# A change to a kernel

A Trainium2 kernel in raw Bass. Each change is traced through the code before it is run; then its result is given, and at the end why.

## The inputs

The reference program's inputs, by name, type and shape:

~~~text
x: float32 [64, 64, 128]
cond_1024: float32 [64, 128]
ctx_1024: float32 [64, 64, 128]
L0_xcond_W_attn: float32 [64, 256]
L0_xcond_b_attn: float32 [64]
L0_xcond_W_comb: float32 [128, 256]
L0_xcond_b_comb: float32 [128]
L0_xcond_W_ih: float32 [128, 128]
L0_xcond_b_ih: float32 [128]
L0_xcond_W_hh: float32 [128, 128]
L0_xcond_b_hh: float32 [128]
L0_xcond_W_out: float32 [128, 128]
L0_xcond_b_out: float32 [128]
L0_ffn_w_router: float32 [128, 16]
L0_ffn_w_fc: float32 [16, 128, 64]
L0_ffn_w_gate: float32 [16, 128, 64]
L0_ffn_w_proj: float32 [16, 64, 128]
L1_xcond_q_mu: float32 [1, 1, 128]
L1_xcond_q_logsig: float32 [1, 1, 128]
L1_xcond_lnkv_g: float32 [128]
L1_xcond_lnkv_b: float32 [128]
L1_xcond_lnq_g: float32 [128]
L1_xcond_lnq_b: float32 [128]
L1_xcond_lnm_g: float32 [128]
L1_xcond_lnm_b: float32 [128]
L1_xcond_lnp_g: float32 [128]
L1_xcond_lnp_b: float32 [128]
L1_xcond_wk: float32 [128, 128]
L1_xcond_bk: float32 [128]
L1_xcond_wv: float32 [128, 128]
L1_xcond_bv: float32 [128]
L1_xcond_wq: float32 [128, 128]
L1_xcond_bq: float32 [128]
L1_xcond_wu: float32 [128, 128]
L1_xcond_bu: float32 [128]
L1_xcond_w1: float32 [128, 128]
L1_xcond_b1: float32 [128]
L1_xcond_w2: float32 [128, 128]
L1_xcond_b2: float32 [128]
L1_ffn_router_w: float32 [8, 128]
L1_ffn_w_gate: float32 [8, 256, 128]
L1_ffn_w_up: float32 [8, 256, 128]
L1_ffn_w_down: float32 [8, 128, 256]
~~~

## The kernel

This version passes the check below. Parts that the changes do not touch are left out, as marked.

~~~python
from contextlib import ExitStack
import concourse.bass as bass
from concourse import mybir
F32 = mybir.dt.float32
# ... lines 5 to 10 stand in the diff
NB, NS, C = 64, 64, 128
P = 128
NT = NB * NS // P
TPG = 4
NG = NT // TPG
BG = NB // 2
E0, H0, CAP = 16, 64, 8
E1, F1 = 8, 256
FC = F1 // P
# ... lines 20 to 24 left out
HIGH12 = 0xFFFFF000
SQ = ["WcxT", "WcaT", "WihT", "WhhT", "WoT", "wk", "wvT", "wu", "wq", "w1", "w2"]
# ... lines 27 to 34 left out
class Chain:
    def __init__(self, eng, sem):
        self.eng, self.sem, self.done, self.n, self.at = eng, sem, 0, 0, 0
    def do(self, ins):
        ins.then_inc(self.sem, 1)
        self.n += 1
        return ins
    def sync(self):
        self.eng.wait_ge(self.sem, self.at + self.n if isinstance(self.at, int) else self.at + self.n)
    def sync_apart(self):
        wait_apart(self.eng, self.sem, self.at + self.n)
    def apart(self, ins):
        self.do(ins)
        self.sync_apart()
    def __call__(self, ins):
        self.do(ins)
        self.sync()
    def loop(self, turn, per_turn):
        self.outer = (self.at, self.n)
        base = self.n + (self.at if isinstance(self.at, int) else 0)
        self.at = turn * per_turn + base if isinstance(self.at, int) else self.at + turn * per_turn + self.n
        self.n = 0
    def end(self, turns, per_turn):
        assert self.n == per_turn, (self.n, per_turn)
        self.at, n = self.outer
        self.n = n + turns * per_turn
def program(nc, d, out):
    ctx = ExitStack()
# ... lines 63 to 75 stand in the diff
        cen = R1[:, :].rearrange("p (j c) -> p j c", j=NT)
        xhat = R23[:, 0:NT * C].rearrange("p (j c) -> p j c", j=NT)
        cenh = R23[:, NT * C:].rearrange("p (j c) -> p j c", j=NT)
        xhT = R45[:, 0:NT * C].rearrange("p (t b) -> p t b", t=NS)
        EWf = R45[:, NT * C:].rearrange("p (j c) -> p j c", j=NT)
        XL = R45[:, NT * C:].rearrange("p (t l) -> p t l", t=NS)
        EWp = [W1B[:, i * NT * C // 2:(i + 1) * NT * C // 2].bitcast(BF16).rearrange("p (j c) -> p j c", j=NT)
# ... lines 83 to 88 stand in the diff
        kT = R1[:, :]
        V = R7[:, :].rearrange("p (j c) -> p j c", j=NT)
# ... lines 91 to 98 stand in the diff
        wsq = sb("wsq", [P, len(SQ), C])
        wat = sb("wat", [P, 2, NS])
        wr0 = sb("wr0", [P, E0])
        wr1 = sb("wr1", [P, E1])
        cols = sb("cols", [P, len(COLS)])
        rows = sb("rows", [P, len(ROWS), C])
        battn = sb("battn", [NB, NS])
        h0T = sb("h0T", [P, NB])
        W = {n: wsq[:, i, :] for i, n in enumerate(SQ)}
        COL = {n: cols[:, i:i + 1] for i, n in enumerate(COLS)}
        ROW = {n: rows[:, i, :] for i, n in enumerate(ROWS)}
# ... lines 110 to 116 left out
        parity = sb("parity", [BG, 2, NS])
        b_h = sb("b_h", [P, 1])
# ... lines 119 to 122 left out
        a16 = sb("a16", [P, NT, 16])
        a8 = sb("a8", [P, NT, 8])
        a4 = sb("a4", [P, NT, 4])
        a2 = sb("a2", [P, NT, 2])
        acc4 = sb("acc4", [P, NT, 4])
        tok = sb("tok", [P, 20, NT])
        (mean, var, std, rstd, rh, rl, rlo, ta, tb, tc, td, te, tf, stopped, keep, inv, sh, sl) = (
            tok[:, i, :] for i in range(18))
        cl = sb("cl", [P, C])
        er = sb("er", [P, C])
# ... lines 133 to 138 stand in the diff
            [sb(f"{n}{g}", [BG] + more) for g in range(2)] for n, more in (
                ("expd", [NS]), ("spread", [2, NS]), ("nmax", [1]), ("esum", [1]), ("rsum", [1])))
        ring = [[sb(f"ring{i}{u}", [P, 512]) for u in range(2)] for i in range(5)]
        vst = [sb(f"vst{u}", [P, TPG, C + 1]) for u in range(2)]
        zero4 = sb("zero4", [P, TPG])
# ... lines 144 to 149 left out
        rsa = sb("rsa", [P, NT])
        nma = sb("nma", [P, NT])
        lg, pb, oh1, oh2, tmpE = (R7[:, i * NT * E0:(i + 1) * NT * E0].rearrange("p (j e) -> p j e", e=E0)
                                  for i in range(5))
        cw = R7[:, 5 * NT * E0:5 * NT * E0 + NT * E1].rearrange("p (j e) -> p j e", e=E1)
        rt = sb("rt", [P, 12, NT])
        (m1, m2, i1, i2, sd1, sd2, sc1, sc2, ra, rb, rc, rd) = (rt[:, i, :] for i in range(12))
        s_x, s_ctx, s_w, s_l0, s_l1, s_cond, s_ctxk, s_out = (
# ... lines 158 to 160 left out
        s_dve, s_pool, s_act, s_pe = (sem(n) for n in ("dve_own", "pool_own", "act_own", "pe_own"))
# ... lines 162 to 164 left out
        def S(name):
            if name not in names:
                names[name] = sem(name)
            return names[name]
        def ds(start, size):
            return slice(start, start + size) if isinstance(start, int) else bass.ds(start, size)
        def one(buf, j):
            return buf[:, j, :] if isinstance(j, int) else buf[:, bass.ds(j, 1), :].rearrange("p a c -> p (a c)")
        def bc(ap, n):
            return ap.unsqueeze(2).to_broadcast([ap.shape[0], ap.shape[1], n])
# ... lines 175 to 180 left out
        def outs(u, i):
            return R1[:, (2 * u + i) * 512:(2 * u + i + 1) * 512]
        def upd_ps(q):
            return bank[6 + q // 2][:, q % 2 * (C + 1):(q % 2 + 1) * (C + 1)]
        def prime(eng, *counts, lead=2):
            for name in counts:
                eng.drain().then_inc(S(name), lead)
        def after(eng, name, k, lead=2):
            wait_apart(eng, S(name), k + 1 + lead)
        def steps(eng, own, stages, marks, peel=2):
            def step(n):
                for fn, lag in stages:
                    if 0 <= n - lag < NG:
                        fn(n - lag, (n - lag) % 2)
            for n in range(peel):
                step(n)
            first = peel // 2
            with eng.Fori(first, NG // 2) as t:
                own.loop(t - first, marks)
                for u in range(2):
                    for fn, lag in stages:
                        fn(t * 2 + (u - lag), (u - lag) % 2)
                own.end(NG // 2 - first, marks)
            for n in range(NG, NG + peel):
                step(n)
# ... lines 206 to 213 left out
        def ln_stats(dve, own, mark, w, k, n, u, src):
            for q in range(TPG):
                own.do(dve.bn_stats(bn6[w][u][:, q], one(src, n * TPG + q)))
            own.sync_apart()
            after(dve, mark + "_rstd", k - 2)
            for q in range(TPG):
                last = dve.bn_aggr(mv[w][u][:, q], bn6[w][u][:, q])
            last.then_inc(S(mark + "_stats"), 1)
        def ln_rstd(pool, own, mark, w, k, n, u):
            after(pool, mark + "_stats", k)
            own(pool.tensor_scalar(ve[w][u][:], mv[w][u][:, :, 1], EPS, None, ALU.add))
            own(pool.tensor_tensor(rs[w][u][:], ve[w][u][:], mhalf[:], ALU.pow))
            own(pool.tensor_tensor(nm[w][u][:], mv[w][u][:, :, 0], rs[w][u][:], ALU.mult))
            own(pool.tensor_copy(group(rsa, n), rs[w][u][:]))
            pool.tensor_tensor(group(nma, n), zero4[:], nm[w][u][:], ALU.subtract).then_inc(S(mark + "_rstd"), 1)
        def ln_scale(act, mark, k, n, u, src, dst):
            after(act, mark + "_rstd", k)
            after(act, mark + "_turned", k - 2)
            for q in range(TPG):
                j = n * TPG + q
                last = act.activation(dst[:, q * C:(q + 1) * C], one(src, j), ACT.Identity,
                                      bias=nma[:, ds(j, 1)], scale=rsa[:, ds(j, 1)])
            last.then_inc(S(mark + "_z"), 1)
        def ln_turn(pe, mark, k, n, u, src, ps):
            after(pe, mark + "_z", k)
            after(pe, mark + "_zT", k - 2)
            for q in range(TPG):
                last = pe.transpose(ps[:, q * C:(q + 1) * C], src[:, q * C:(q + 1) * C], ident[:])
            last.then_inc(S(mark + "_turned"), 1)
        def pool_rest(pool, own):
            prime(pool, "a_rstd", "hidden_staged")
            def stage_hidden(n, u):
                after(pool, "y", n - 2)
                pool.tensor_copy(ring[0][u][:].rearrange("p (b t) -> p b t", t=NS), HT[:, ds(n * 8, 8), :])\
                    .then_inc(S("hidden_staged"), 1)
            steps(pool, own, [(stage_hidden, 0), (lambda n, u: ln_rstd(pool, own, "a", 0, n, n, u), 1)], 8)
# ... lines 250 to 253 left out
            prime(pool, "outs_staged")
            def stage_outs(n, u):
                after(pool, "outs_turned", n - 2)
                pool.tensor_copy(ring[3][u][:].rearrange("p (b e s) -> p e b s", b=4, e=E0),
                                 OT[:, :, ds(n * 8, 4), :]).then_inc(S("outs_staged"), 1)
            steps(pool, own, [(stage_outs, 0)], 0)
            phase_end(pool, 7)
            prime(pool, "kv_rstd")
            steps(pool, own, [(lambda n, u: ln_rstd(pool, own, "kv", 0, n, n, u), 0)], 8)
            own(pool.memset(V[:, :, C:C + 1], 1.0))
            phase_end(pool, 8)
            prime(pool, "noise_rstd")
# ... lines 266 to 268 left out
            steps(pool, own, [(lambda n, u: ln_rstd(pool, own, "noise", 0, n, n, u), 0), (condition, 0)], 8)
            phase_end(pool, 9)
            prime(pool, "q_rstd", "k_staged", "v_staged", "m_rstd", "p_rstd", "sums_staged")
            for it in range(ITERS):
                def k_of(n, it=it):
                    return n + it * NG
                def stage_k(n, u):
                    after(pool, "attn_logits", k_of(n - 2))
                    pool.tensor_copy(ring[3][u][:], kT[:, ds(n * 512, 512)]).then_inc(S("k_staged"), 1)
# ... lines 278 to 280 left out
                steps(pool, own, [(lambda n, u: ln_rstd(pool, own, "q", 0, k_of(n), n, u), 0), (stage_k, 1),
                                  (stage_v, 2)], 8, peel=4)
                phase_end(pool, 10 + 2 * it)
                def stage_sums(n, u):
                    after(pool, "mlp_added", k_of(n - 2))
                    pool.tensor_tensor(tile4(3, u), group(slots, n), group(condb, n), ALU.add)\
                        .then_inc(S("sums_staged"), 1)
                steps(pool, own, [(lambda n, u: ln_rstd(pool, own, "m", 0, k_of(n), n, u), 0), (stage_sums, 1),
# ... lines 289 to 298 stand in the diff
            tt, tsc, stt = dve.tensor_tensor, dve.tensor_scalar, dve.scalar_tensor_tensor
            L, pr_, h1_, h2_, t_ = (b[:, :, 0:e] for b in (lg, pb, oh1, oh2, tmpE))
            idx = iotaE[:, 0:e].unsqueeze(1).to_broadcast([P, NT, e])
            own(dve.tensor_reduce(ra, L, AX_X, ALU.max))
            tt(pr_, L, bc(ra, e), ALU.subtract).then_inc(S("route_shifted"), 1)
# ... lines 304 to 315 left out
        def dve_rest(dve, own):
            tt, tsc, stt = dve.tensor_tensor, dve.tensor_scalar, dve.scalar_tensor_tensor
            prime(dve, "a_stats", "logits_kept")
            def add_output(n, u):
                after(dve, "y", n)
                for q in range(TPG):
                    j = n * TPG + q
                    own.do(stt(one(X, j), bank[u][:, q * C:(q + 1) * C], keep[:, ds(j, 1)], one(X, j),
                               ALU.mult, ALU.add))
                own.sync_apart()
                ln_stats(dve, own, "a", 0, n, n, u, X)
            def keep_logits(k, n, u, e):
                after(dve, "router", k)
                dve.tensor_copy(group(lg, n)[:, :, 0:e], bank[4 + u][:, 0:TPG * e].rearrange("p (q e) -> p q e", e=e))\
                    .then_inc(S("logits_kept"), 1)
            steps(dve, own, [(add_output, 0), (lambda n, u: keep_logits(n, n, u, E0), 2)], 16)
# ... lines 332 to 334 left out
            for k, (oh, i, sd, sc) in enumerate(((oh1, i1, sd1, sc1), (oh2, i2, sd2, sc2))):
                ps = bank[k][:].rearrange("p (j e) -> p j e", e=E0)
                dve.wait_ge(S("counted"), k + 1)
                own(tt(tmpE, ps, oh, ALU.mult))
                own(dve.tensor_reduce(ra, tmpE, AX_X, ALU.add))
                own(tsc(ra, ra, -1.0, None, ALU.add))
                own.do(tsc(rb, ra, float(CAP), None, ALU.is_lt))
                own(tsc(rc, ra, float(CAP - 1), None, ALU.min))
                own(stt(sc, i, float(CAP), rc, ALU.mult, ALU.add))
                own(tsc(sc, sc, 100.0 * CAP, None, ALU.add))
                own(stt(sd, sc, 1.0, rb, ALU.add, ALU.mult))
                own(tsc(sd, sd, -1.0, None, ALU.add))
            phase_end(dve, 4)
            prime(dve, "places", "placed_hi")
            def places(n, u):
                after(dve, "dispatched", n - 2)
                for q in range(TPG):
                    j = n * TPG + q
                    own.do(tsc(ring[2][u][:, q * C:(q + 1) * C], iota[:], sd1[:, ds(j, 1)], None, ALU.is_equal))
                own.sync()
                for q in range(TPG):
                    j = n * TPG + q
                    cs = slice(q * C, (q + 1) * C)
                    last = stt(ring[1][u][:, cs], iota[:], sd2[:, ds(j, 1)], ring[2][u][:, cs], ALU.is_equal, ALU.add)
                last.then_inc(S("places"), 1)
            def keep_hi(n, u):
                after(dve, "dispatched", n)
                dve.tensor_copy(BT[:, :, ds(n * 8 + 4, 4), :],
                                bank[2 * u + 1][:].rearrange("p (b e s) -> p e b s", b=4, e=E0))\
                    .then_inc(S("placed_hi"), 1)
            steps(dve, own, [(places, 0), (keep_hi, 1)], 8)
# ... lines 366 to 377 left out
            prime(dve, "weights", "x_added")
            def weights(n, u):
                after(dve, "weights_turned", n - 2)
                for q in range(TPG):
                    j = n * TPG + q
                    cs = slice(q * C, (q + 1) * C)
                    own.do(tsc(ring[0][u][:, cs], iota[:], sc1[:, ds(j, 1)], m1[:, ds(j, 1)], ALU.is_equal, ALU.mult))
                    own.do(tsc(ring[1][u][:, cs], iota[:], sc2[:, ds(j, 1)], m2[:, ds(j, 1)], ALU.is_equal, ALU.mult))
                own.sync()
                tt(ring[0][u][:], ring[0][u][:], ring[1][u][:], ALU.add).then_inc(S("weights"), 1)
            def add_collected(n, u):
                after(dve, "collected", n)
                tt(group(X, n), group(X, n), bank4(6 + u), ALU.add).then_inc(S("x_added"), 1)
            steps(dve, own, [(weights, 0), (add_collected, 2)], 16)
            phase_end(dve, 7)
            prime(dve, "kv_stats", "v_kept")
            for i, (sem_, dst, bk) in enumerate((("wvu", wvu[:], bank[6][:, 0:C]), ("bvu", bvu[:], bank[7][:, 0:C]))):
# ... lines 395 to 403 left out
            steps(dve, own, [(lambda n, u: ln_stats(dve, own, "kv", 0, n, n, u, ctxk), 0), (keep_v, 2)], 8)
            phase_end(dve, 8)
            prime(dve, "noise_stats", "noise_turned")
            def begin_slots(n, u):
# ... lines 408 to 414 stand in the diff
                def k_of(n, it=it):
                    return n + it * NG
                def attn_max(n, u):
                    after(dve, "attn_logits", k_of(n))
                    own(dve.tensor_reduce(ta4[u][:], bank[4 + u][:, 0:TPG * NS].rearrange("p (q s) -> p q s", s=NS),
                                          AX_X, ALU.max))
                    tsc(mx[u][:], ta4[u][:], -SCALE, None, ALU.mult).then_inc(S("attn_max"), 1)
                def attn(n, u):
                    after(dve, "attn_exp", k_of(n))
                    own(dve.reciprocal(tb4[u][:], sm[u][:]))
                    for q in range(TPG):
                        cs = slice(q * NS, (q + 1) * NS)
                        last = tsc(ring[4][u][:, cs], ring[4][u][:, cs], tb4[u][:, q:q + 1], EPS_ATTN, ALU.mult, ALU.add)
                    last.then_inc(S("attn"), 1)
                def update(n, u):
                    after(dve, "updated", k_of(n))
                    for q in range(TPG):
                        own.do(dve.reciprocal(tc4[u][:, q:q + 1], upd_ps(q)[:, C:C + 1]))
                    own.sync()
                    for q in range(TPG):
                        s_ = one(slots, n * TPG + q)
                        last = own.do(stt(s_, upd_ps(q)[:, 0:C], tc4[u][:, q:q + 1], s_, ALU.mult, ALU.add))
                    own.sync()
                    dve.nop().then_inc(S("updated_kept"), 1)
                steps(dve, own, [(lambda n, u: ln_stats(dve, own, "q", 0, k_of(n), n, u, slots), 0),
                                 (update, 4), (attn_max, 2), (attn, 3)], 28, peel=4)
                phase_end(dve, 10 + 2 * it)
                def add_mlp(n, u):
# ... lines 443 to 445 left out
                    after(dve, "mlp_added", k_of(n))
                    ln_stats(dve, own, "p", 1, k_of(n), n, u, slots)
                def affine(n, u):
                    after(dve, "p_z", k_of(n))
# ... lines 450 to 463 stand in the diff
            own(dve.reciprocal(rb, ra))
            own.do(tt(m1, m1, rb, ALU.mult))
            own(tt(m2, m2, rb, ALU.mult))
            own.do(tt(oh1[:, :, 0:E1], oh1[:, :, 0:E1], bc(m1, E1), ALU.mult))
            own(tt(oh2[:, :, 0:E1], oh2[:, :, 0:E1], bc(m2, E1), ALU.mult))
            own(tt(cw, oh1[:, :, 0:E1], oh2[:, :, 0:E1], ALU.add))
            phase_end(dve, 16)
            prime(dve, "y_added")
            prime(dve, "prod", lead=2 * FC)
            units = E1 * FC
            def add_expert(n, e):
                after(dve, "ffn_y", n * E1 + e)
                own.sync()
                for q in range(TPG):
                    j = n * TPG + q
                    own.do(stt(one(X, j), bank[6 + e % 2][:, q * C:(q + 1) * C], one(cw, j)[:, e:e + 1], one(X, j),
# ... lines 480 to 482 left out
            with dve.Fori(0, NG) as n:
                own.loop(n, E1 * TPG)
                for e in range(E1):
                    for f in range(FC):
                        k = e * FC + f
                        after(dve, "ffn_up", n * units + k)
                        after(dve, "ffn_silu", n * units + k)
                        after(dve, "ffn_y", n * E1 + (e - 2))
# ... lines 491 to 493 left out
                add_expert(n, E1 - 1)
                own.end(NG, E1 * TPG)
            phase_end(dve, 17)
        def act_rest(act, own):
            prime(act, "a_z", "a_zT")
            def keep_zT(mark, k, n, u, src, dst, g=None, b=None, free=None):
                after(act, mark + "_turned", k)
                after(act, free, k - 2)
                if g is None:
                    act.activation(dst, src, ACT.Copy).then_inc(S(mark + "_zT"), 1)
                else:
                    act.activation(dst, src, ACT.Identity, bias=b, scale=g).then_inc(S(mark + "_zT"), 1)
            steps(act, own, [(lambda n, u: keep_zT("a", n, n, u, bank[2 + u][:], ring[2][u][:], free="router"), 2),
                             (lambda n, u: ln_scale(act, "a", n, n, u, X, ring[1][u]), 1)], 0)
# ... lines 508 to 511 left out
            prime(act, "rows_scaled", "placed_lo")
            def scale_rows(n, u):
                after(act, "dispatched", n - 2)
                for q in range(TPG):
                    j = n * TPG + q
                    last = act.activation(ring[0][u][:, q * C:(q + 1) * C], one(X, j), ACT.Identity,
                                          bias=nma[:, ds(j, 1)], scale=rsa[:, ds(j, 1)])
                last.then_inc(S("rows_scaled"), 1)
            def keep_lo(n, u):
                after(act, "dispatched", n)
                act.activation(BT[:, :, ds(n * 8, 4), :], bank[2 * u][:].rearrange("p (b e s) -> p e b s", b=4, e=E0),
                               ACT.Copy).then_inc(S("placed_lo"), 1)
            steps(act, own, [(scale_rows, 0), (keep_lo, 1)], 0)
# ... lines 525 to 537 left out
            def weights_T(n, u):
                after(act, "weights_turned", n)
                after(act, "collected", n - 2)
                act.activation(ring[2][u][:], bank[u][:], ACT.Copy).then_inc(S("weights_T"), 1)
            def outs_kept(n, u):
                after(act, "outs_turned", n)
                act.activation(outs(u, 0), bank[2 + u][:], ACT.Copy).then_inc(S("outs_lo"), 1)
                act.activation(outs(u, 1), bank[4 + u][:], ACT.Copy).then_inc(S("outs_hi"), 1)
            def stage_hi(n, u):
                after(act, "outs_turned", n - 2)
                act.activation(ring[4][u][:].rearrange("p (b e s) -> p e b s", b=4, e=E0),
                               OT[:, :, ds(n * 8 + 4, 4), :], ACT.Copy).then_inc(S("outs_staged_hi"), 1)
# ... lines 550 to 565 left out
            steps(act, own, [(lambda n, u: ln_scale(act, "noise", n, n, u, X, ring[0][u]), 0)], 0)
            phase_end(act, 9)
            prime(act, "q_z", "q_zT", "q_kept", "attn_exp", "m_z", "m_zT", "gelu", "p_z")
            for it in range(ITERS):
                def k_of(n, it=it):
                    return n + it * NG
                def keep_q(n, u):
                    after(act, "q", k_of(n))
                    after(act, "attn_logits", k_of(n - 2))
                    act.activation(ring[2][u][:], bank[2 + u][:], ACT.Identity, bias=COL["bq"]).then_inc(S("q_kept"), 1)
# ... lines 576 to 591 left out
                def gelu(n, u):
                    after(act, "mlp_hidden", k_of(n))
                    after(act, "mlp", k_of(n - 2))
                    act.activation(ring[2][u][:], bank[2 + u][:], ACT.Gelu, bias=COL["b1"]).then_inc(S("gelu"), 1)
# ... lines 596 to 608 left out
            act.activation(pb[:, :, 0:E1], pb[:, :, 0:E1], ACT.Exp).then_inc(S("route_exp"), 1)
# ... lines 610 to 621 left out
        def pe_rest(pe, own):
            mm = pe.matmul
            prime(pe, "y", "a_turned", "router")
            def hidden_out(n, u):
                after(pe, "hidden_staged", n)
                after(pe, "a_stats", n - 2)
                for q in range(TPG):
                    ps = bank[u][:, q * C:(q + 1) * C]
# ... lines 630 to 643 left out
            mm(bank[0][:], tri[:], rows1, start=True, stop=True).then_inc(S("counted"), 1)
            mm(bank[1][:], tri[:], rows2, start=True, stop=False)
            mm(bank[1][:], blk[:], rows1, start=False, stop=True).then_inc(S("counted"), 1)
# ... lines 647 to 712 left out
            mm(bank[6][:, 0:C], W["wvT"], W["wu"], start=True, stop=True).then_inc(S("folded"), 1)
            mm(bank[7][:, 0:C], bvb[:], W["wu"], start=True, stop=True).then_inc(S("folded"), 1)
            pe.wait_ge(S("folded_kept"), 2)
            prime(pe, "kv_turned", "k", "v")
            def keys_values(n, u):
                after(pe, "kv_zT", n)
                after(pe, "k_kept", n - 2)
                mm(bank[2 + u][:], W["wk"], ring[1][u][:], start=True, stop=True).then_inc(S("k"), 1)
                after(pe, "v_kept", n - 2)
                for q in range(TPG):
                    last = mm(bank[4 + u][:, q * C:(q + 1) * C], ring[1][u][:, q * C:(q + 1) * C], wvu[:],
                              start=True, stop=True)
                last.then_inc(S("v"), 1)
            steps(pe, own, [(keys_values, 1), (lambda n, u: ln_turn(pe, "kv", n, n, u, ring[0][u], bank[u]), 0)], 0)
            phase_end(pe, 8)
            phase_end(pe, 9)
            prime(pe, "q_turned", "q", "attn_logits", "updated", "m_turned", "mlp_hidden", "mlp")
            for it in range(ITERS):
                def k_of(n, it=it):
                    return n + it * NG
                def queries(n, u):
                    after(pe, "q_zT", k_of(n))
                    after(pe, "q_kept", k_of(n - 2))
                    mm(bank[2 + u][:], W["wq"], ring[1][u][:], start=True, stop=True).then_inc(S("q"), 1)
                def attn_logits(n, u):
# ... lines 738 to 740 left out
                    for b in range(2 * TPG):
                        q, r = b // 2, b % 2
                        cs = slice(b * NS, (b + 1) * NS)
                        last = mm(bank[4 + u][r * NS:(r + 1) * NS, q * NS:(q + 1) * NS], ring[3][u][:, cs],
                                  ring[2][u][:, cs], start=True, stop=True)
                    last.then_inc(S("attn_logits"), 1)
                def updates(n, u):
# ... lines 748 to 750 left out
                    for b in range(2 * TPG):
                        q, r = b // 2, b % 2
                        rs_ = slice(r * NS, (r + 1) * NS)
                        last = mm(upd_ps(q)[rs_, :], ring[4][u][rs_, q * NS:(q + 1) * NS], vst[u][rs_, q, :],
                                  start=True, stop=True)
                    last.then_inc(S("updated"), 1)
                steps(pe, own, [(attn_logits, 2), (queries, 1), (updates, 3),
                                (lambda n, u: ln_turn(pe, "q", k_of(n), n, u, ring[0][u], bank[u]), 0)],
                      0, peel=4)
                phase_end(pe, 10 + 2 * it)
                def mlp_hidden(n, u):
                    after(pe, "m_zT", k_of(n))
                    after(pe, "gelu", k_of(n - 2))
                    mm(bank[2 + u][:], W["w1"], ring[1][u][:], start=True, stop=True).then_inc(S("mlp_hidden"), 1)
                def mlp(n, u):
                    after(pe, "gelu", k_of(n))
                    after(pe, "mlp_added", k_of(n - 2))
                    for q in range(TPG):
                        last = mm(bank[4 + u][:, q * C:(q + 1) * C], ring[2][u][:, q * C:(q + 1) * C], W["w2"],
                                  start=True, stop=True)
                    last.then_inc(S("mlp"), 1)
                steps(pe, own, [(mlp, 2), (mlp_hidden, 1),
                                (lambda n, u: ln_turn(pe, "m", k_of(n), n, u, ring[0][u], bank[u]), 0)], 0, peel=4)
                phase_end(pe, 11 + 2 * it)
            prime(pe, "f_turned", "f_router")
            def router_f(n, u):
                router("f", n + NG, n, u, wr1, E1, ring[2][u])
                pe.nop().then_inc(S("f_router"), 1)
            steps(pe, own, [(router_f, 1), (lambda n, u: ln_turn(pe, "f", n, n, u, ring[0][u], bank[u]), 0)], 0)
            phase_end(pe, 16)
            pe.wait_ge(s_l1, 32)
            prime(pe, "ffn_gate", "ffn_up", "ffn_y")
            units = E1 * FC
            def down(n, e):
                after(pe, "prod", n * units + (e * FC + FC - 1), 2 * FC)
                after(pe, "y_added", n * E1 + (e - 2))
                for q in range(TPG):
                    for f in range(FC):
# ... lines 789 to 804 stand in the diff
            phase_end(pe, 17)
        @block.sync
        def _(sp):
            sp.dma_start(X[:], d["x"]).then_inc(s_x, 16)
            sp.dma_start(ctxT, d["ctxT"]).then_inc(s_ctx, 16)
            for buf, name in ((wsq, "wsq"), (wat, "wat"), (cols, "cols"), (rows, "rows"), (battn, "battn"),
                              (h0T, "h0T"), (wr0, "wr0"), (wr1, "wr1")):
                sp.dma_start(buf[:], d[name]).then_inc(s_w, 16)
# ... lines 813 to 820 left out
            sp.dma_start(wgu, d["wgu"]).then_inc(s_l1, 16)
            sp.dma_start(wdn, d["wdn"]).then_inc(s_l1, 16)
            sp.wait_ge(s_phase, 4 * LAST)
            sp.dma_start(out, X[:]).then_inc(s_out, 16)
            sp.wait_ge(s_out, 16)
        psL = [bank[g][0:BG, 0:NS] for g in range(2)]
        psT = [bank[2 + g][:, 0:BG] for g in range(2)]
        psC = [bank[4 + g][:, 0:2 * BG] for g in range(2)]
        psH = [bank[6 + g][:, 0:BG] for g in range(2)]
        def scan(eng, pair):
            pair(0, 0, None, None, False, True)
            pair(1, 0, 0, 0, False, True)
            with eng.Fori(1, NS) as t:
                pair(0, t, 1, t - 1, True, True)
                pair(1, t, 0, t, True, True)
            pair(0, NS, 1, NS - 1, True, False)
            pair(1, NS, None, None, True, False)
        @block.gpsimd
        def _(pool):
# ... lines 840 to 847 left out
            for b in range(2):
                own(pool.memset(blk[b * NS:(b + 1) * NS, b * NS:(b + 1) * NS], 1.0))
# ... lines 850 to 852 left out
                             allow_small_or_imprecise_dtypes=True))
            own(pool.affine_select(out=tri[:], in_=blk[:], compare_op=ALU.is_ge, fill=0.0, base=0,
                                   pattern=[[1, P]], channel_multiplier=-1))
            own(pool.memset(parity[:], 0.0))
            for k in range(BG // 2 + 1):
# ... lines 858 to 863 stand in the diff
                own(pool.tensor_tensor(EWf[:, js], EWf[:, js], EWp[0][:, js], ALU.subtract))
                own(pool.tensor_copy(EWp[1][:, js], EWf[:, js]))
# ... lines 866 to 872 stand in the diff
                own.loop(j, 12)
                c, q, ch = one(cen, j), one(xhat, j), one(cenh, j)
                rh_, rl_, rlo_ = (v[:, ds(j, 1)].to_broadcast([P, C]) for v in (rh, rl, rlo))
                own.do(pool.tensor_tensor(cl[:], c, ch, ALU.subtract))
                own.apart(pool.tensor_tensor(er[:], ch, rh_, ALU.mult))
                own.do(pool.tensor_tensor(er[:], er[:], q, ALU.subtract))
                own.apart(pool.tensor_tensor(pr[:], ch, rl_, ALU.mult))
                own.do(pool.tensor_tensor(er[:], er[:], pr[:], ALU.add))
                own.apart(pool.tensor_tensor(pr2[:], cl[:], rh_, ALU.mult))
                own.do(pool.tensor_tensor(er[:], er[:], pr2[:], ALU.add))
                own.apart(pool.tensor_tensor(pr[:], cl[:], rl_, ALU.mult))
                own.do(pool.tensor_tensor(er[:], er[:], pr[:], ALU.add))
# ... lines 885 to 887 left out
                own.end(NT, 12)
            c4 = cen.rearrange("p j (k i) -> p i j k", k=4)
            own.apart(pool.tensor_tensor(acc4[:], c4[:, 0], c4[:, 1], ALU.add))
            with pool.Fori(2, C // 4) as i:
                own.loop(i - 2, 1)
                own.apart(pool.tensor_tensor(acc4[:], acc4[:], c4[:, bass.ds(i, 1)].rearrange("p a j k -> p (a j) k"),
                                       ALU.add))
                own.end(C // 4 - 2, 1)
# ... lines 896 to 902 left out
        def _(dve):
            own = Chain(dve, s_dve)
            tt, tsc, stt = dve.tensor_tensor, dve.tensor_scalar, dve.scalar_tensor_tensor
            x16 = X[:].rearrange("p j (i l) -> p i j l", l=16)
# ... lines 907 to 916 left out
            own(tsc(mean, ta, 1.0 / C, None, ALU.mult))
            own(tt(cen, X[:], bc(mean, C), ALU.subtract))
            own.do(tt(sq, cen, cen, ALU.mult))
            own(tsc(cenh.bitcast(U32), cen.bitcast(U32), HIGH12, None, ALU.bitwise_and))
# ... lines 921 to 929 left out
            own.do(tsc(var, tc, 1.0 / C, EPS, ALU.mult, ALU.add))
# ... lines 931 to 933 left out
            def split(hi, lo, a):
                own(tsc(hi.bitcast(U32), a.bitcast(U32), HIGH12, None, ALU.bitwise_and))
                own(tt(lo, a, hi, ALU.subtract))
            def product_error(ah, al, bh, bl, prod, err, t):
                own(tt(err, ah, bh, ALU.mult))
                own(tt(err, err, prod, ALU.subtract))
# ... lines 940 to 942 left out
            for _ in range(2):
# ... lines 944 to 947 left out
                own(tt(ta, var, td, ALU.subtract))
                own(tt(ta, ta, te, ALU.subtract))
# ... lines 950 to 956 left out
            own(tsc(ta, td, -1.0, 1.0, ALU.mult, ALU.add))
            own(tt(ta, ta, te, ALU.subtract))
            own(tt(rlo, rstd, ta, ALU.mult))
            for j in range(0, NT, TPG):
                tt(xhat[:, j:j + TPG], cen[:, j:j + TPG], bc(rstd[:, j:j + TPG], C), ALU.mult)\
# ... lines 962 to 967 stand in the diff
                dve.wait_ge(S("xl_ready"), n + 1)
                tt(XL[0:NB, n * 8:(n + 1) * 8, :], bank[n % 2][0:NB, :].rearrange("b (t l) -> b t l", l=NS),
                   battn[:].unsqueeze(1).to_broadcast([NB, 8, NS]), ALU.add).then_inc(S("xl_taken"), 1)
            phase_end(dve, 1)
            def pair(a, ta_, b, tb_, end, begin):
                if b is not None:
                    dve.wait_ge(S(f"exp_ready{b}"), tb_ + 1)
                    own(dve.reciprocal(rsum[b][:], esum[b][:]))
                    stt(spread[b][:], expd[b][:].unsqueeze(1).to_broadcast([BG, 2, NS]), rsum[b][:],
                        parity[:], ALU.mult, ALU.mult).then_inc(S(f"spread_ready{b}"), 1)
                if end:
                    dve.wait_ge(S(f"attended{a}"), ta_)
                    own(dve.tensor_reduce(comb[a][:], psC[a].rearrange("p (b k) -> p b k", k=2), AX_X, ALU.add))
                    tsc(comb[a][:], comb[a][:], COL["b_comb"], 0.0, ALU.add, ALU.max)\
                        .then_inc(S(f"comb_ready{a}"), 1)
                if b is not None:
                    dve.wait_ge(S(f"turned{b}"), tb_ + 1)
                    own(dve.tensor_copy(awb[b][:, :, 0], psT[b]))
                    tt(awb[b][:, :, 1], psT[b], awb[b][:, :, 0], ALU.subtract).then_inc(S(f"placed{b}"), 1)
                if begin:
# ... lines 988 to 993 stand in the diff
                own.loop(t - 1, 6)
                pair(0, t, 1, t - 1, True, True)
                pair(1, t, 0, t, True, True)
                own.end(NS - 1, 6)
            pair(0, NS, 1, NS - 1, True, False)
            pair(1, NS, None, None, True, False)
            dve.wait_ge(S("quotients_summed"), 1)
            tsc(stopped, tc, 0.0, None, ALU.is_equal).then_inc(S("flags_ready"), 1)
            dve.wait_ge(S("flags_summed"), 1)
            own.do(tsc(keep, bank[0][:, 0:NT], 0.0, None, ALU.is_equal))
# ... lines 1004 to 1006 left out
        def _(act):
            own = Chain(act, s_act)
# ... lines 1009 to 1011 left out
            for n in range(NG):
                act.wait_ge(S("ew_ready"), n + 1)
                js = slice(n * TPG, (n + 1) * TPG)
                ps = bank[n % 4][:].rearrange("p (j c) -> p j c", j=TPG)
                own.do(act.activation(EWf[:, js], ps, ACT.Copy))
# ... lines 1017 to 1022 stand in the diff
            act.preload_act_table(ACT.Exp)
            def pair(a, ta_, b, tb_, end, begin):
                if b is not None:
                    act.wait_ge(S(f"max_ready{b}"), tb_ + 1)
                    act.activation(expd[b][:], psL[b], ACT.Exp, bias=nmax[b][:], accum_out=esum[b][:])\
                        .then_inc(S(f"exp_ready{b}"), 1)
                if end:
# ... lines 1030 to 1035 stand in the diff
            act_rest(act, own)
        @block.tensor
        def _(pe):
            mm = pe.matmul
            own = Chain(pe, s_pe)
            pe.wait_ge(s_const, 1)
            pe.wait_ge(s_ctx, 16)
            pe.wait_ge(s_w, 16 * 8)
            for n in range(NG):
                if n >= 4:
                    pe.wait_ge(s_act, 2 * (n - 3))
                for q in range(TPG):
                    j = n * TPG + q
                    last = mm(bank[n % 4][:, q * C:(q + 1) * C], ctxT[:, j * P:(j + 1) * P], W["WcaT"],
                              start=True, stop=True)
                last.then_inc(S("ew_ready"), 1)
            for n in range(NG):
                pe.wait_ge(S("xhat_ready"), n + 1)
                if n >= 4:
                    pe.wait_ge(s_act, 2 * NG + n - 3)
                for q in range(TPG):
                    last = pe.transpose(bank[4 + n % 4][:, q * C:(q + 1) * C], xhat[:, n * TPG + q, :], ident[:])
                last.then_inc(S("xt_ready"), 1)
            pe.wait_ge(s_act, 3 * NG)
            for n in range(NG):
                if n >= 2:
                    pe.wait_ge(S("xl_taken"), n - 1)
                for i in range(8):
                    last = mm(bank[n % 2][0:NB, i * NS:(i + 1) * NS], xhT[:, n * 8 + i, :], wat[:, 0, :],
# ... lines 1065 to 1067 left out
            def attention(g, t, pairs):
                if pairs[0] == 0:
                    pe.wait_ge(S(f"placed{g}"), t + 1)
                for p in pairs:
                    for i in range(3):
                        last = mm(psC[g][:, 4 * p:4 * p + 4], EWp[i][:, g * (BG // 2) + p, :],
                                  awb[g][:, 2 * p:2 * p + 2, :].rearrange("p b k -> p (b k)"),
                                  start=False, stop=(i == 2), skip_group_check=True)
                if pairs[-1] == BG // 2 - 1:
                    last.then_inc(S(f"attended{g}"), 1)
            def pair(a, ta_, b, tb_, end, begin):
                if b is not None:
                    wait_apart(pe, S(f"spread_ready{b}"), tb_ + 1)
                    pe.transpose(psT[b], spread[b][:].rearrange("b a l -> b (a l)"),
                                 ident[0:BG, 0:BG]).then_inc(S(f"turned{b}"), 1)
                if end:
                    pe.wait_ge(S(f"comb_ready{a}"), ta_)
                    mm(psH[a], W["WihT"], comb[a][:], start=False, stop=True, skip_group_check=True)\
                        .then_inc(S(f"hidden_ready{a}"), 1)
                if begin:
                    mm(psL[a], ident[:, a * BG:(a + 1) * BG], one(XL, ta_), start=True, stop=False)
                if b is not None:
                    attention(b, tb_, range(0, 5))
                if begin:
                    pe.wait_ge(S(f"h_ready{a}"), ta_ + 1)
                    mm(psL[a], h[a][:], wat[:, 1, :], start=False, stop=True).then_inc(S(f"logits_ready{a}"), 1)
                if b is not None:
# ... lines 1095 to 1104 stand in the diff
            phase_end(pe, 2)
            pe_rest(pe, own)
def kernel(**inputs):
    import numpy as np
    import concourse.bacc as bacc
    from concourse.bass_utils import run_bass_kernel_spmd as run
    a = {k: np.asarray(v) for k, v in inputs.items()}
    def tiles(t):
        return t.reshape(NT, P, C).transpose(1, 0, 2)
# ... lines 1114 to 1116 left out
    squares = {"WcxT": Wc[:, :C].T, "WcaT": Wc[:, C:].T, "WihT": a[r + "W_ih"].T, "WhhT": a[r + "W_hh"].T,
# ... lines 1118 to 1125 left out
    arrays = {
        "x": tiles(a["x"]),
        "ctxT": a["ctx_1024"].reshape(NB * NS, C).T,
        "ctx_tok": tiles(a["ctx_1024"]),
        "condb": tiles(np.broadcast_to(a["cond_1024"][:, None, :], (NB, NS, C))),
# ... lines 1131 to 1134 left out
        "battn": np.broadcast_to(a[r + "b_attn"][None], (NB, NS)),
# ... lines 1136 to 1140 left out
        "wgu": np.concatenate([a["L1_ffn_w_gate"], a["L1_ffn_w_up"]], 1).transpose(2, 0, 1),
        "wdn": a["L1_ffn_w_down"].reshape(E1, C, FC, P).transpose(3, 0, 2, 1).reshape(P, E1 * FC, C),
# ... lines 1143 to 1145 left out
    for name, v in arrays.items():
        v = np.ascontiguousarray(v)
        given[f"{name}_dram"] = v
        d[name] = nc.dram_tensor(f"{name}_dram", v.shape, F32, kind="ExternalInput").ap()
    out = nc.dram_tensor("out_dram", (P, NT, C), F32, kind="ExternalOutput").ap()
    program(nc, d, out)
    res = run(nc, [given], core_ids=[0])
    return res.results[0]["out_dram"].transpose(1, 0, 2).reshape(NB, NS, C)
~~~

## The check

Each version is built for the chip and then run in the instruction-level simulator with its race detector on. The run must end, and the outputs must be finite and agree with the reference within bounds. A version can fail by a data race, a semaphore race, a deadlock, NaN or inf, wrong values, a read of memory that it has not written, or a refusal by the build. The simulator fills memory that was never written with NaN and refuses most reads of bytes that still belong to an earlier tile.

## Change 1, to the kernel above

~~~diff
--- before.py
+++ after.py
@@ -5,6 +5,7 @@
 BF16 = mybir.dt.bfloat16
 F16 = mybir.dt.float16
 U32 = mybir.dt.uint32
+F32R = mybir.dt.float32r
 ALU = mybir.AluOpType
 ACT = mybir.ActivationFunctionType
 AX_X = mybir.AxisListType.X
@@ -63,13 +64,19 @@
     with ctx:
         def sb(name, shape, dt=F32):
             return ctx.enter_context(nc.sbuf_tensor(name, shape, dt))
+        def under(name, shape, dt):
+            with nc.sbuf_tensor(name, shape, dt) as t:
+                return t
         def sem(name):
             return ctx.enter_context(nc.semaphore(name))
         bank = [ctx.enter_context(nc.psum_tensor(f"bank{i}", [P, 512], F32)) for i in range(8)]
         X = sb("X", [P, NT, C])
+        zT2_0 = under("zT_high_", [P, NT * C], F32R)
         R1 = sb("R1", [P, NT * C])
         R23 = sb("R23", [P, 2 * NT * C])
+        wgu2_ = under("weights_halves", [P, 2, E1, 2 * F1], F32R)
         R45 = sb("R45", [P, 2 * NT * C])
+        zT2_1 = under("zT_low", [P, NT * C], F32R)
         R6 = sb("R6", [P, NT * C])
         R7 = sb("R7", [P, NT * C + NT])
         W1B = sb("W1B", [P, E1 * 2 * F1 + E1 * FC * C])
@@ -83,6 +90,7 @@
                for i in range(3)]
         HT = R6[:, :].rearrange("p (b t) -> p b t", t=NS)
         ctxT = R7[:, 0:NT * C]
+        xh16 = R7[:, 0:NT * C].bitcast(F16).rearrange("p (t b k) -> p t b k", t=NS, k=2)
         sq = R45[:, 0:NT * C].rearrange("p (j c) -> p j c", j=NT)
         BT = R23[:, :].rearrange("p (e b s) -> p e b s", e=E0, b=NB)
         OT = R45[:, :].rearrange("p (e b s) -> p e b s", e=E0, b=NB)
@@ -91,8 +99,9 @@
         slots = R23[:, 0:NT * C].rearrange("p (j c) -> p j c", j=NT)
         condb = R23[:, NT * C:].rearrange("p (j c) -> p j c", j=NT)
         ctxk = R6[:, :].rearrange("p (j c) -> p j c", j=NT)
-        zTa = R1[:, :]
         wgu = W1B[:, 0:E1 * 2 * F1].rearrange("p (e f) -> p e f", e=E1)
+        zT2 = [zT2_0[:], zT2_1[:]]
+        wgu2 = [wgu2_[:, i] for i in range(2)]
         wdn = W1B[:, E1 * 2 * F1:].rearrange("p (e c) -> p e c", e=E1 * FC)
         wgf = W1B[:, 0:E0 * 2 * H0].rearrange("p (e f) -> p e f", e=E0)
         wpj = W1B[:, E0 * 2 * H0:E0 * 2 * H0 + E0 // 2 * C].rearrange("p (e c) -> p e c", e=E0 // 2)
@@ -133,6 +142,8 @@
         pr = sb("pr", [P, C])
         pr2 = sb("pr2", [P, C])
         h = [sb(f"h{g}", [P, BG]) for g in range(2)]
+        h16 = [sb(f"h16{g}", [P, 2, BG], F16) for g in range(2)]
+        WP = {n: sb(n + "_parts", [P, 3, C], BF16) for n in ("WcxT", "WhhT")}
         comb = [sb(f"comb{g}", [P, BG]) for g in range(2)]
         awb = [sb(f"awb{g}", [P, BG, 2], F16) for g in range(2)]
         expd, spread, nmax, esum, rsum = (
@@ -289,10 +300,11 @@
                                   (lambda n, u: ln_rstd(pool, own, "p", 1, k_of(n), n, u), 3)], 16, peel=4)
                 phase_end(pool, 11 + 2 * it)
             prime(pool, "f_rstd", "zT_kept")
-            def keep_zT(n, u):
-                after(pool, "f_zT", n)
-                pool.tensor_copy(zTa[:, ds(n * 512, 512)], ring[2][u][:]).then_inc(S("zT_kept"), 1)
-            steps(pool, own, [(lambda n, u: ln_rstd(pool, own, "f", 0, n, n, u), 0), (keep_zT, 1)], 8)
+            def low_zT(n, u):
+                after(pool, "zT_high", n)
+                pool.tensor_tensor(zT2[1][:, ds(n * 512, 512)], ring[2][u][:], ring[1][u][:], ALU.subtract)\
+                    .then_inc(S("zT_kept"), 1)
+            steps(pool, own, [(lambda n, u: ln_rstd(pool, own, "f", 0, n, n, u), 0), (low_zT, 1)], 8)
             phase_end(pool, 16)
             phase_end(pool, 17)
         def route(dve, own, e, pos):
@@ -408,7 +420,15 @@
                 after(dve, "noise_z", n)
                 own(tt(tile4(0, u), tile4(0, u), beside(qsig[:]), ALU.mult))
                 tt(group(slots, n), tile4(0, u), beside(ROW["q_mu"]), ALU.add).then_inc(S("noise_turned"), 1)
-            steps(dve, own, [(lambda n, u: ln_stats(dve, own, "noise", 0, n, n, u, X), 0), (begin_slots, 1)], 10)
+            dve.wait_ge(s_l1, 32)
+            def split_weights(n, u):
+                w = W1B[:, ds(n * 512, 512)]
+                hi, lo = (wgu2[i][:, ds(n, 1)].rearrange("p a f -> p (a f)") for i in range(2))
+                own(tsc(ring[1][u][:].bitcast(U32), w.bitcast(U32), HIGH12, None, ALU.bitwise_and))
+                own.do(dve.tensor_copy(hi, ring[1][u][:]))
+                own.do(tt(lo, w, ring[1][u][:], ALU.subtract))
+            steps(dve, own, [(lambda n, u: ln_stats(dve, own, "noise", 0, n, n, u, X), 0), (split_weights, 0),
+                             (begin_slots, 1)], 16)
             phase_end(dve, 9)
             prime(dve, "q_stats", "attn_max", "attn", "updated_kept", "m_stats", "mlp_added", "p_stats", "p_turned")
             for it in range(ITERS):
@@ -450,14 +470,19 @@
                     own(tt(tile4(4, u), tile4(4, u), beside(ROW["p_g"]), ALU.mult))
                     tt(group(slots, n), tile4(4, u), beside(ROW["p_b"]), ALU.add).then_inc(S("p_turned"), 1)
                 steps(dve, own, [(lambda n, u: ln_stats(dve, own, "m", 0, k_of(n), n, u, slots), 0),
-                                 (affine, 4), (add_mlp, 3)], 18, peel=4)
+                                 (add_mlp, 3), (affine, 4)], 18, peel=4)
                 phase_end(dve, 11 + 2 * it)
-            prime(dve, "f_stats")
+            prime(dve, "f_stats", "zT_high")
             def add_slots(n, u):
                 own.do(tt(group(X, n), group(X, n), group(slots, n), ALU.add))
                 own.sync_apart()
                 ln_stats(dve, own, "f", 0, n, n, u, X)
-            steps(dve, own, [(add_slots, 0), (lambda n, u: keep_logits(n + NG, n, u, E1), 2)], 10)
+            def high_zT(n, u):
+                after(dve, "f_zT", n)
+                after(dve, "zT_kept", n - 2)
+                own(tsc(ring[1][u][:].bitcast(U32), ring[2][u][:].bitcast(U32), HIGH12, None, ALU.bitwise_and))
+                dve.tensor_copy(zT2[0][:, ds(n * 512, 512)], ring[1][u][:]).then_inc(S("zT_high"), 1)
+            steps(dve, own, [(add_slots, 0), (high_zT, 1), (lambda n, u: keep_logits(n + NG, n, u, E1), 2)], 12)
             dve.wait_ge(S("logits_kept"), 2 + 2 * NG)
             route(dve, own, E1, False)
             own(tt(ra, m1, m2, ALU.add))
@@ -789,16 +814,19 @@
                         last = mm(bank[6 + e % 2][:, q * C:(q + 1) * C], ring[2 + f][e % 2][:, q * C:(q + 1) * C],
                                   wdn[:, e * FC + f, :], start=(f == 0), stop=(f == FC - 1))
                 last.then_inc(S("ffn_y"), 1)
+            def product(ps, e, at, n, name):
+                for i, (w_, z_) in enumerate(((0, 0), (1, 0), (0, 1))):
+                    last = mm(ps, wgu2[w_][:, e, at:at + P], zT2[z_][:, ds(n * 512, 512)],
+                              start=(i == 0), stop=(i == 2))
+                last.then_inc(S(name), 1)
             with pe.Fori(0, NG) as n:
                 for e in range(E1):
                     for f in range(FC):
                         k = n * units + e * FC + f
                         after(pe, "ffn_silu", k - FC)
-                        mm(bank[f][:], wgu[:, e, f * P:(f + 1) * P], zTa[:, ds(n * 512, 512)],
-                           start=True, stop=True).then_inc(S("ffn_gate"), 1)
+                        product(bank[f][:], e, f * P, n, "ffn_gate")
                         after(pe, "prod", k - FC, 2 * FC)
-                        mm(bank[2 + f][:], wgu[:, e, F1 + f * P:F1 + (f + 1) * P], zTa[:, ds(n * 512, 512)],
-                           start=True, stop=True).then_inc(S("ffn_up"), 1)
+                        product(bank[2 + f][:], e, F1 + f * P, n, "ffn_up")
                     if e > 0:
                         down(n, e - 1)
                 down(n, E1 - 1)
@@ -858,6 +886,13 @@
                 own(pool.affine_select(out=parity[:], in_=parity[:], compare_op=ALU.not_equal, fill=1.0,
                                        base=-2 * k, pattern=[[-1, 2], [0, NS]], channel_multiplier=1))
             pool.nop().then_inc(s_const, 1)
+            pool.wait_ge(s_w, 16 * 8)
+            for name in ("WcxT", "WhhT"):
+                part = WP[name]
+                own(pool.tensor_copy(part[:, 0], W[name]))
+                own(pool.tensor_tensor(pr[:], W[name], part[:, 0], ALU.subtract))
+                own(pool.tensor_copy(part[:, 1], pr[:]))
+                own(pool.tensor_tensor(part[:, 2], pr[:], part[:, 1], ALU.subtract))
             for n in range(NG):
                 js = slice(n * TPG, (n + 1) * TPG)
                 pool.wait_ge(s_act, 2 * (n + 1))
@@ -866,7 +901,6 @@
                 own(pool.tensor_tensor(EWp[2][:, js], EWf[:, js], EWp[1][:, js], ALU.subtract))
             pool.nop().then_inc(S("ew_split"), 1)
             phase_end(pool, 1)
-            pool.wait_ge(s_w, 16 * 8)
             for g in range(2):
                 pool.tensor_copy(h[g][:], h0T[:, g * BG:(g + 1) * BG]).then_inc(S(f"h_ready{g}"), 1)
             with pool.Fori(0, NT) as j:
@@ -962,6 +996,10 @@
                     .then_inc(S("xhat_ready"), 1)
             dve.wait_ge(s_w, 16 * 8)
             own.do(tt(b_h[:], COL["b_ih"], COL["b_hh"], ALU.add))
+            for n in range(NG):
+                dve.wait_ge(s_act, 2 * NG + n + 1)
+                hi, lo = (xh16[:, :, n * 8:(n + 1) * 8, k] for k in range(2))
+                tt(lo, xhT[:, :, n * 8:(n + 1) * 8], hi, ALU.subtract)
             dve.wait_ge(S("ew_split"), 1)
             own.do(dve.memset(XL[NB:P], 0.0))
             for n in range(NG):
@@ -988,6 +1026,9 @@
                     dve.wait_ge(S(f"logits_ready{a}"), ta_ + 1)
                     dve.tensor_reduce(nmax[a][:], psL[a], AX_X, ALU.max, negate=True)\
                         .then_inc(S(f"max_ready{a}"), 1)
+                if begin and end:
+                    dve.wait_ge(S(f"h_kept{a}"), ta_)
+                    tt(h16[a][:, 1], h[a][:], h16[a][:, 0], ALU.subtract).then_inc(S(f"h_split{a}"), 1)
             pair(0, 0, None, None, False, True)
             pair(1, 0, 0, 0, False, True)
             with dve.Fori(1, NS) as t:
@@ -1017,6 +1058,8 @@
                 own.do(act.activation(EWp[0][:, js], ps, ACT.Copy))
             for n in range(NG):
                 act.wait_ge(S("xt_ready"), n + 1)
+                act.activation(xh16[:, :, n * 8:(n + 1) * 8, 0].rearrange("p t b -> p b t"),
+                               bank[4 + n % 4][:].rearrange("p (b t) -> p b t", t=NS), ACT.Copy)
                 own.do(act.activation(xhT[:, :, n * 8:(n + 1) * 8].rearrange("p t b -> p b t"),
                                       bank[4 + n % 4][:].rearrange("p (b t) -> p b t", t=NS), ACT.Copy))
             phase_end(act, 1)
@@ -1030,6 +1073,7 @@
                     act.wait_ge(S(f"hidden_ready{a}"), ta_)
                     act.activation(h[a][:], psH[a], ACT.Tanh, bias=b_h[:]).then_inc(S(f"h_ready{a}"), 1)
                     to = HT[:, a * BG:(a + 1) * BG, ds(ta_ - 1, 1)].rearrange("p b a -> p (b a)")
+                    act.activation(h16[a][:, 0], psH[a], ACT.Tanh, bias=b_h[:])
                     act.activation(to, psH[a], ACT.Tanh, bias=b_h[:]).then_inc(S(f"h_kept{a}"), 1)
             scan(act, pair)
             phase_end(act, 2)
@@ -1095,10 +1139,16 @@
                     attention(b, tb_, range(5, BG // 2))
                 if begin:
                     if end:
-                        pe.wait_ge(S(f"h_kept{a}"), ta_)
-                    mm(psH[a], W["WhhT"], h[a][:], start=True, stop=False, skip_group_check=True)
-                    mm(psC[a][:, 0:2 * BG:2], W["WcxT"], one(xhT, ta_)[:, a * BG:(a + 1) * BG],
-                       start=True, stop=False, skip_group_check=True)
+                        pe.wait_ge(S(f"h_split{a}"), ta_)
+                        for i in range(3):
+                            for k in range(2):
+                                mm(psH[a], WP["WhhT"][:, i], h16[a][:, k], start=(i + k == 0), stop=False,
+                                   skip_group_check=True)
+                    else:
+                        mm(psH[a], W["WhhT"], h[a][:], start=True, stop=False, skip_group_check=True)
+                    x_t = xh16[:, ds(ta_, 1), a * BG:(a + 1) * BG].rearrange("p t b k -> p (t b k)")
+                    for i in range(3):
+                        mm(psC[a], WP["WcxT"][:, i], x_t, start=(i == 0), stop=False, skip_group_check=True)
             scan(pe, pair)
             pe.wait_ge(S("flags_ready"), 1)
             mm(bank[0][:, 0:NT], tri[:], stopped, start=True, stop=True).then_inc(S("flags_summed"), 1)
~~~

### Trace

1. Hunks in order.
 - `F32R` and `under()` are added. `zT2_0` lies where R1 goes, `wgu2_` where R45 goes, `zT2_1` where R6 goes. `zTa` goes away.
 - `xh16` is an fp16 view of R7. `h16` and `WP` are new buffers.
 - Pool phase 16: `keep_zT` becomes `low_zT` (semaphores zT_high, zT_kept).
 - DVE phase 9 gains `split_weights` on ring[1] (10 → 16 marks). Phase 11 swaps `add_mlp` and `affine`. Phase 16 gains `high_zT` (10 → 12).
 - The PE expert product becomes three F32R matmuls.
 - Pool splits WcxT and WhhT, and its s_w wait moves up.
 - DVE writes the low half of `xh16` and of `h16` (h_split). Act writes the high halves. PE's scan uses 16-bit operands.

2. Overlays. NT*C = 4096 floats, 16 KiB. `zT2_0` and R1 are both 16 KiB. `wgu2_` is 2*8*512 = 8192 floats, the size of R45. `zT2_1` equals R6. Each is released at once, so the next allocation of the same size takes its place. Growth is 256 B for `h16` and 2*3*128*2 = 1536 B for `WP`. The total cannot be formed, since the list of ROWS is left out. The tensor name "zT_high_" differs from the semaphore name "zT_high".

3. Is R45 free from phase 9 to 17? Its names are sq, xhT, EWf, XL and OT. The last, OT, is read by `stage_outs`, before `phase_end(pool, 7)`. The later buffers kT (R1), V (R7), slots and condb (R23) lie elsewhere. R1's last user is kT, in the attention phases; R6's is ctxk in phase 8. `zT2` is written in phase 16, behind those ends.

4. `xh16` covers 64*64*2 fp16 = 4096 floats of R7, the same bytes as ctxT. Could Act overwrite ctxT while PE still reads it? Act first waits `S("xt_ready")` ≥ 1, raised by a transpose issued after all 32 ctxT matmuls, and the Trainium skill's TensorE page says matmuls complete in program order. This closes it.

5. DVE low half: `dve.wait_ge(s_act, 2 * NG + n + 1)`. Act makes two marks per n in the EW loop (16), then one per n after writing both `xh16` high and xhT; n=0 waits 17, n=7 waits 24. The high-half activation carries no mark but precedes the marked one on a strict FIFO engine, as in `scale_rows`, which publishes only its last activation. Does the earlier DVE wait block Act? Act needs xt_ready, hence xhat_ready, which DVE issued just before. EW needs nothing that DVE issues after this wait. No cycle. PE reads the halves in the scan, after `phase_end(dve, 1)` and the later `xl_taken` marks.

6. Pool split: part0 = bf16(W), pr = W − part0, part1, part2, each under `own(...)`. All steps wait for the previous one. `pr` is reused later in the same chain. The s_w wait comes earlier and still precedes the h0T copy. The chain's eight extra marks enter `base` in `loop`. s_w has eight DMAs and the wait is 128, the full sum.

7. Scan, group 0. At t=1 Act writes h (h_ready), h16 high, HT (h_kept=1). DVE waits h_kept ≥ 1, writes `h16[a][:, 1]`, h_split=1. PE waits h_split ≥ 1. At t=63 all are 63. At t=64 `begin` is False, so neither side makes or awaits h_split. Group 1 matches. At t=0 the `else` keeps the fp32 h matmul.

8. The removed PE wait on h_kept guarded psH against Act's reads. Does Act at t+1 overwrite h16 or h under a reader? Act waits hidden_ready t+1, raised by PE after the t matmuls, which themselves came after h_split t. Both the DVE read and the PE read are covered.

9. Can the new DVE wait deadlock? In a pair DVE issues comb_ready, placed, nmax, and only then waits h_kept. h_kept needs hidden_ready from PE, which needs the comb_ready already given. `own.loop(t - 1, 6)`: three own calls per pair, the new tt uses none, so six holds.

10. psC columns. Before, the even columns got Wcx·x and the odd ones were opened by attention. Now x_t is (b,k) over 64 columns, high in even and low in odd; three weight parts, start only at i=0. Attention adds awb in the same (b,k) layout and `comb` sums k. Values agree to about 22 bits. bf16 weights against fp16 moving data already occur with EWp and awb.

11. Phase 9. `split_weights` adds three marks per n: (4+3+1)*2 = 16. ring[1] is written, awaited, then read twice. Act's ln_scale uses ring[0]. Pool's `condition` body is left out, but its count of 8 is ln_rstd's alone. `dve.wait_ge(s_l1, 32)` needs both weight loads; the sync lines before them are left out, so it is not shown which phase they wait for. W1B's earlier users are EWp, up to the scan, and wgf and wpj, which belong to the first expert layer.

12. Phase 11 order. Step s now does add_mlp(s−3), then affine(s−4). add_mlp waits mlp(s−3) and p_rstd(s−5). p_rstd(s−5) comes from stats two steps back. p_z(k) needs p_turned(k−2), older than either. The two touch different slots groups. Marks stay (4+4+1)*2 = 18. Act's stage order is left out.

13. Phase 16. zT_kept starts at 2: high_zT n=0 waits 1, n=1 waits 2, n=2 waits 3, given by low_zT(0). n=7 waits 8. zT_high starts at 2: low_zT n waits n+3. Marks (5+1)*2 = 12. ring[1][u] is rewritten only after Pool's low_zT two groups back. ring[2] is read by DVE and Pool before zT_kept, the count on which its reuse by Act already depended; Act's line is left out. Pool does f_rstd(n) before low_zT(n−1), so DVE's add_slots is not starved.

14. Expert product: wgu2 high·high, low·high, high·low, with start and stop once. `[128,128]` weights by `[128,512]` moving fills one bank. Both operands are written as F32R by DVE or Pool. The low·low term dropped is near 2^-22 relative.

15. Forecast. Nothing printed breaks. The riskiest new access is `h16` shared by Act, DVE and PE, closed by `pe.wait_ge(S(f"h_split{a}"), ta_)`. Remaining risk lies in the sync waits not printed, the space total, and the builder's rules for F32R and released tensors. A pass is the forecast.

Verdict before the run: it passes the check (chance of passing: 77 in 100).

### Result

The version passed the check.

## Why change 1 passed

A near version failed with a data race:

~~~text
PsumBankConflict: PSUM bank conflict (core 0): DVE READ(bank4) and the earlier Activation READ(bank4) both use PSUM bank 4, partitions 0-31, and nothing orders them: the earlier instruction is Activation instruction #19 and engine DVE is only synchronized with Activation instructions through #18.
Prior Instruction I-6827 : ACT Activation out=[dt.float32@R45_set:[[8192, 128], [1, 8], [64, 64]]] in=[dt.float32@bank4_set:[[512, 128], [1, 512]], 0, 1, 0] func=ActivationFunctionType.Copy  update:S[act_own]++1
[cut]
~~~

From that version to this one:

~~~diff
--- before.py
+++ after.py
@@ -998,8 +998,7 @@
             own.do(tt(b_h[:], COL["b_ih"], COL["b_hh"], ALU.add))
             for n in range(NG):
-                dve.wait_ge(S("xh_hi"), n + 1)
-                hi, lo = (xh16[:, :, n * 8:(n + 1) * 8, k].rearrange("p t b -> p b t") for k in range(2))
-                tt(lo, bank[4 + n % 4][:].rearrange("p (b t) -> p b t", t=NS), hi, ALU.subtract)\
-                    .then_inc(S("xh_lo"), 1)
+                dve.wait_ge(s_act, 2 * NG + n + 1)
+                hi, lo = (xh16[:, :, n * 8:(n + 1) * 8, k] for k in range(2))
+                tt(lo, xhT[:, :, n * 8:(n + 1) * 8], hi, ALU.subtract)
             dve.wait_ge(S("ew_split"), 1)
             own.do(dve.memset(XL[NB:P], 0.0))
@@ -1061,6 +1060,5 @@
                 act.wait_ge(S("xt_ready"), n + 1)
                 act.activation(xh16[:, :, n * 8:(n + 1) * 8, 0].rearrange("p t b -> p b t"),
-                               bank[4 + n % 4][:].rearrange("p (b t) -> p b t", t=NS), ACT.Copy)\
-                    .then_inc(S("xh_hi"), 1)
+                               bank[4 + n % 4][:].rearrange("p (b t) -> p b t", t=NS), ACT.Copy)
                 own.do(act.activation(xhT[:, :, n * 8:(n + 1) * 8].rearrange("p t b -> p b t"),
                                       bank[4 + n % 4][:].rearrange("p (b t) -> p b t", t=NS), ACT.Copy))
@@ -1100,5 +1098,4 @@
                 if n >= 4:
                     pe.wait_ge(s_act, 2 * NG + n - 3)
-                    pe.wait_ge(S("xh_lo"), n - 3)
                 for q in range(TPG):
                     last = pe.transpose(bank[4 + n % 4][:, q * C:(q + 1) * C], xhat[:, n * TPG + q, :], ident[:])
~~~

The change reads each transposed bank a second time: Act copies `bank[4 + n % 4]` into `xh16`, then into `xhT`. The fp16 remainder also needs that value, and taking it straight from the bank is where it could most easily break.

The near version did that. DVE waited `dve.wait_ge(S("xh_hi"), n + 1)`, raised by Act's first read, and then read the bank while Act's second read could still be running. The message names a DVE read of bank4 against I-6827. Its R45 output and `act_own` update fit the `xhT` copy. Act #19 is unordered and DVE is synchronized only through #18, likely the `xh_hi` copy.

The rule comes from the message and from the Trainium skill's PSUM page: two engines on one bank and quadrant collide, reads against reads included.

This version waits `dve.wait_ge(s_act, 2 * NG + n + 1)`, 17 for n=0 and 24 for n=7, a mark on the second read. It then subtracts from `xhT` in SBUF, so DVE leaves the bank alone. PE's reuse needs only `2 * NG + n - 3`, which is 17 at n=4, after both Act reads. The collision on a chip was not run.

The trace in hindsight. The forecast was right. Step 5 decided it: it recounts the marks as 16, then 17 to 24, and ties the DVE read to the marked `xhT` copy. It never says that DVE thereby stays out of the PSUM bank, nor checks PE's refill at n=4, wait 17. Step 15 picked `h16` as riskiest; the near version broke at `xh16`.



Step 2 rests on a guess that a released tensor's space is reused in place. Steps 11, 12 and 13 lean on left-out lines: the sync waits, Act's stage order and Act's reuse of ring[2]. The pass settles these doubts, and F32R acceptance, for the build and the simulator only.

To carry over. When a second engine is to use a PSUM result that another engine copies out more than once, check that its wait covers the last of those reads, or that it reads the SBUF copy instead; read against read on one bank and quadrant is a conflict too.
